# A change to a kernel

A Trainium2 kernel in raw Bass. Each change is traced through the code before it is run; then its result is given, and at the end why.

## The inputs

From the reference program:

~~~python
kernel_name = 'mk_early_fusion_d4_tok_img256_r4_555438'
~~~

The reference program's inputs, by name, type and shape:

~~~text
x: float32 [4, 1, 128, 512]
txt: float32 [4, 512, 64]
L0_tok_W: float32 [64, 64]
L0_tok_b: float32 [64]
L0_tok_pos_embed: float32 [1, 1024, 64]
L0_attn_Wq: float32 [64, 64]
L0_attn_bq: float32 [64]
L0_attn_Wk: float32 [64, 64]
L0_attn_bk: float32 [64]
L0_attn_Wv: float32 [64, 64]
L0_attn_bv: float32 [64]
L0_ffn_Wr: float32 [64, 8]
L0_ffn_br: float32 [8]
L0_ffn_W1: float32 [8, 64, 128]
L0_ffn_b1: float32 [8, 128]
L0_ffn_W2: float32 [8, 128, 64]
L0_ffn_b2: float32 [8, 64]
L0_ffn_gamma: float32 [64]
L0_ffn_beta: float32 [64]
L1_attn_w_qkv: float32 [192, 64]
L1_attn_b_qkv: float32 [192]
L1_attn_w_proj: float32 [64, 64]
L1_attn_b_proj: float32 [64]
L1_ffn_route_id: int32 [64]
L1_ffn_Wi: float32 [128, 64]
L1_ffn_bi: float32 [128]
L1_ffn_Wr: float32 [2, 16, 128, 128]
L1_ffn_br: float32 [2, 16, 128]
L1_ffn_Ws: float32 [2, 1, 128, 128]
L1_ffn_bs: float32 [2, 1, 128]
L1_ffn_Wo: float32 [64, 128]
L1_ffn_bo: float32 [64]
L2_attn_W: float32 [64, 64]
L2_attn_b: float32 [64]
L2_ffn_router_w: float32 [32, 64]
L2_ffn_router_b: float32 [32]
L2_ffn_W1: float32 [32, 64, 16]
L2_ffn_b1: float32 [32, 16]
L2_ffn_W2: float32 [32, 16, 64]
L2_ffn_b2: float32 [32, 64]
L3_attn_ln_gamma: float32 [64]
L3_attn_ln_beta: float32 [64]
L3_attn_Wq: float32 [64, 64]
L3_attn_bq: float32 [64]
L3_attn_Wk: float32 [64, 64]
L3_attn_bk: float32 [64]
L3_attn_Wv: float32 [64, 64]
L3_attn_bv: float32 [64]
L3_attn_Wpos: float32 [64, 64]
L3_attn_u_bias: float32 [4, 16]
L3_attn_v_bias: float32 [4, 16]
L3_attn_Wout: float32 [64, 64]
L3_attn_bout: float32 [64]
L3_ffn_ln1_w: float32 [64]
L3_ffn_ln2_w: float32 [64]
L3_ffn_wq: float32 [64, 64]
L3_ffn_wk: float32 [32, 64]
L3_ffn_wv: float32 [32, 64]
L3_ffn_wo: float32 [64, 64]
L3_ffn_router_w: float32 [8, 64]
L3_ffn_w1: float32 [8, 170, 64]
L3_ffn_w2: float32 [8, 64, 170]
L3_ffn_w3: float32 [8, 170, 64]
~~~

## The kernel

This version passes the check below. Parts that the changes do not touch are left out, as marked.

~~~python
import concourse.bass as bass
from concourse import mybir
from contextlib import ExitStack
import numpy as np
# ... lines 5 to 10 stand in the diff
B, D, P = 4, 64, 128
NP_, NT = 1024, 512
S = NP_ + NT
T = S // P
TP = NP_ // P
NB = S // 512
# ... lines 17 to 22 left out
HEADS, DH = 4, 16
E3, HC3 = 8, 85
TOPK = 64
# ... lines 26 to 28 left out
NEG = -4e30
# ... lines 30 to 32 left out
SIGNALS = {
# ... lines 34 to 58 left out
    "attn3a": {"queries_alone": 24, "probs_ready": 24, "pt_by_act": 48, "scores_ready": 24, "side_ready": 24,
        "pt_psum": 72, "ctx_ready": 24, "vec_step": 48, "side_read": 24, "max_ready": 24, "pt_by_vec": 24,
        "ctx_copied": 24},
    "rel3b": {"pool_step": 6, "rot_used": 6, "qv_ready": 6, "content_ready": 6, "q_psum": 6, "k_psum": 6,
        "rot_psum": 6, "k_copied": 6, "rot_ready": 6},
# ... lines 64 to 80 stand in the diff
        ("wr0", 65, E0), ("w1_0", 65, E0 * F0), ("w2_0", P, E0 * D), ("b2_0", P, E0 * D), ("gamma0", P, D), ("beta0", P, D),
        ("q1", 65, D), ("k1", 65, D), ("v1", 65, D), ("proj1", 65, D),
        ("wi1", 65, HID1), ("ws1", P, 2 * HID1), ("bs1", P, 2), ("wo1", P, D), ("bo1", P, D),
        ("w2a", 65, D), ("rw2", 65, E2), ("w1_2", P, C2 * P), ("w2_2", P, C2 * D), ("b2_2", P, D),
# ... lines 85 to 93 stand in the diff
for _name, _rows, _cols in const_layout():
    CONST_AT[_name] = (_rows, _at, _cols)
# ... lines 96 to 101 stand in the diff
        names = ["phase_left", "res_free"] + sorted({n for p in SIGNALS.values() for n in p})
# ... lines 103 to 109 left out
        return sum(SIGNALS[p].get(name, 0) for p in phases[:phases.index(phase)])
    def ended(self, phase):
        return (self.phases(phase).index(phase) + 1) * ENGINES
    def end_pass(self, eng, passes):
        eng.drain().then_inc(self.pass_ended, 1)
# ... lines 115 to 124 left out
class Phase:
    def __init__(self, ledger, name):
        self.led, self.name, self.mine = ledger, name, {}
    def mark(self, name):
        self.mine[name] = self.mine.get(name, 0) + 1
        seen = self.led.seen.setdefault(self.name, {})
        seen[name] = seen.get(name, 0) + 1
        return self.led.sems[name], 1
    def after(self, name, k):
        return self.led.sems[name], self.led.before(self.name, name) + k
    def own(self, name):
        return self.after(name, self.mine[name])
    def leave(self, eng):
        eng.drain().then_inc(self.led.sems["phase_left"], 1)
        eng.wait_ge(self.led.sems["phase_left"], self.led.ended(self.name))
PLAN = [
    ["embed", "attn0", "mean0"],
    ["route0"],
    ["moe0", "qkv1", "attn1", "moe1", "sim2", "attn2", "moe2", "rel3a", "attn3a", "rel3b", "attn3b",
# ... lines 144 to 159 stand in the diff
        sq = sb("sq", [P, T, D])
        ctxt = sb("ctxt", [P, T, D])
        res = sb("res", [P, T, D])
        v = sb("v", [P, T, D])
        hall = sb("hall", [P, B, T * D])
        xt = sb("xt", [P, S])
# ... lines 166 to 176 stand in the diff
        rowsum = sb("rowsum", [P, 48])
        qz = sb("qz", [P, HEADS, 2, P])
        rinv = sb("rinv", [P, 48])
# ... lines 180 to 195 left out
        ps = ctx.enter_context(nc.psum_tensor("ps", [P, 8, 512], F32))
        xp = qup[0:65, 0, 0:NP_]
        txt_in = qup[:, 1, 0:(T - TP) * D].rearrange("p (t d) -> p t d", d=D)
        prob = big[:, 0:2 * S].rearrange("p (s n) -> p s n", s=2)
# ... lines 200 to 207 left out
        qt = qlo[:, 0, :]
        kt = qlo[:, 1, :]
# ... lines 210 to 217 stand in the diff
        xx = big[:, 4608:4608 + T * P].rearrange("p (t r d) -> p t r d", r=2, d=D)
        def K(name):
            rows, at, cols = CONST_AT[name]
            return cst[0:rows, at:at + cols]
# ... lines 222 to 228 stand in the diff
        cand_left = spare[:, n_cand:2 * n_cand]
# ... lines 230 to 234 left out
        led = Ledger(nc, ctx)
        def dsem(name):
            return ctx.enter_context(nc.semaphore(name))
        consts_in = dsem("consts_in")
        patches_in = dsem("patches_in")
# ... lines 240 to 246 stand in the diff
                eng.wait_ge(*ph.own("vec_step"))
            return link
        def pool_chain(ph, pool):
            def link(ins):
                ins.then_inc(*ph.mark("pool_step"))
                pool.wait_ge(*ph.own("pool_step"))
# ... lines 253 to 257 left out
        def norm_vec(ph, dve, src, dst, n, centre=True, eps=LN_EPS):
# ... lines 259 to 288 left out
                nc.gpsimd.tensor_tensor(st[:, 4, t], st[:, 3, t], K("half")[:, t], ALU.pow).then_inc(*ph.mark("rstd_ready"))
# ... lines 290 to 293 left out
        def ready_vec(ph, dve, name="normed"):
            nc.vector.tensor_copy(st[:, 15, 0:1], st[:, 4, 0:1]).then_inc(*ph.mark(name))
        def transpose_pe(ph, src, banks, width=D):
# ... lines 297 to 300 left out
        def transpose_act(ph, act, dst, banks, n0=0, width=D):
# ... lines 302 to 304 left out
        def rows_pe(ph, w, src, banks, name, n=D):
# ... lines 306 to 357 left out
        def stack_act(ph, act):
            transpose_act(ph, act, xt, [0, 1, 2])
            for i, (hd, j, w) in enumerate(stack_blocks()):
                act.wait_ge(*ph.after("stack_psum", i + 1))
                nc.scalar.activation((q_stack, k_stack)[w][:, hd, 512 * j:512 * (j + 1)].bitcast(F32R), ps[:, 3 + i % 5, :],
                                     ACT.Identity, scale=(float(32 ** -0.5), 1.0)[w]).then_inc(*ph.mark("high_ready"))
        def stack_vec(ph, dve):
            for i, (hd, j, w) in enumerate(stack_blocks()):
                dve.wait_ge(*ph.after("high_ready", i + 1))
                for a, b in (((64, 128),), ((32, 64), (96, 128)))[w]:
                    part = (q_stack, k_stack)[w][a:b, hd, 512 * j:512 * (j + 1)]
                    ins = nc.vector.scalar_tensor_tensor(part.bitcast(F32R), ps[a:b, 3 + i % 5, :],
                                                         (float(32 ** -0.5), 1.0)[w], part, ALU.mult, ALU.subtract)
                ins.then_inc(*ph.mark("low_ready"))
            for i in range(2):
# ... lines 373 to 379 stand in the diff
            return sum(groups(kind, q) for _, q in units_of(kind)[:u])
        def slot_of(kind, u):
            return 0 if kind == "attn2" else u % 2
# ... lines 383 to 399 stand in the diff
            link = pool_chain(ph, pool)
            for u, (hd, q) in enumerate(units_of(kind)):
                slot, rows = head_rows(kind, hd)
                if u >= 2:
                    pool.wait_ge(*ph.after("side_ready" if kind.startswith("attn3") else "scores_ready", u - 1))
                src = qlo[rows, hd % 2, :] if kind.startswith("attn3") else qt[rows, :]
                nc.gpsimd.tensor_copy(qz[rows, slot, u % 2, :], src[:, q * P:(q + 1) * P]).then_inc(*ph.mark("queries_alone"))
                pool.wait_ge(*ph.own("queries_alone"))
        def attn_pe(ph, pe, kind):
            units = units_of(kind)
            def scores(u, j):
# ... lines 411 to 415 left out
                bank = ps[:, 3 * (u % 2) + j, :]
# ... lines 417 to 513 left out
            eng.wait_ge(*ph.after("pt_psum", before_groups(kind, u) + g + 1))
# ... lines 515 to 517 left out
        def attn_act(ph, act, kind):
            units = units_of(kind)
            def exps(u):
                q = units[u][1]
                n = tiles(kind, q) * P
                if kind == "attn2":
                    act.wait_ge(*ph.after("sparse_ready", u + 1))
                    src, bias = sparse, 0.0
                else:
                    act.wait_ge(*ph.after("max_ready", u + 1))
                    src = ps[:, 3 * (u % 2):3 * (u % 2) + NB, :].rearrange("p b n -> p (b n)")[:, 0:n]
                    bias = negmax[:, u:u + 1]
                if kind == "attn2" and u >= 1:
# ... lines 531 to 538 stand in the diff
                if u >= 2:
                    act.wait_ge(*ph.after("sparse_ready", u - 1))
                nc.scalar.copy(row_copy[u % 2], ps[:, 3 * (u % 2):3 * (u % 2) + NB, :].rearrange("p b n -> p (b n)"))\
                    .then_inc(*ph.mark("row_copied"))
            if kind == "attn2":
                copy_row(0)
                copy_row(1)
            else:
                exps(0)
            for u in range(len(units)):
                if kind == "attn2":
                    if u + 2 < len(units):
                        copy_row(u + 2)
                    exps(u)
                for g in range(groups(kind, units[u][1])):
                    if copier(kind, g) == "pt_by_act":
                        copy_group(ph, act, kind, u, g, nc.scalar.copy)
                    if g == 0 and u + 1 < len(units) and kind != "attn2" and not kind.startswith("attn3"):
                        exps(u + 1)
                if u + 1 < len(units) and kind.startswith("attn3"):
                    exps(u + 1)
        def attn_vec(ph, dve, kind, dest):
# ... lines 561 to 576 left out
            def place_side(u):
                hd, q = units[u]
                flat = ps[:, 3 * (u % 2):3 * (u % 2) + NB, :].rearrange("p b n -> p (b n)")
                dve.wait_ge(*ph.after("scores_ready", u + 1))
# ... lines 581 to 586 left out
                dve.wait_ge(*ph.own("side_read"))
            def maxima(u):
                hd, q = units[u]
                n = tiles(kind, q) * P
# ... lines 591 to 599 stand in the diff
                    def beside(step):
                        if ahead and step == 4:
# ... lines 602 to 605 left out
                    src = cand[u % 2]
                    for r in range(TOPK // 8):
                        nc.vector.max(top8[:, r, :], src).then_inc(*ph.mark("vec_step"))
                        k = ph.mine["vec_step"]
                        beside(2 * r)
                        dve.wait_ge(*ph.after("vec_step", k))
                        nc.vector.match_replace(cand_left, top8[:, r, :], src, -4.0).then_inc(*ph.mark("vec_step"))
# ... lines 613 to 615 left out
                        src = cand_left
# ... lines 617 to 627 left out
                    with dve.If(any_row > 0):
                        src = row
                        for r in range(TOPK // 8):
                            nc.vector.max(top8[:, r, :], src)
                            dve.drain()
                            nc.vector.match_replace(sparse, top8[:, r, :], src, -4.0)
                            dve.drain()
                            src = sparse
                        nc.vector.scalar_tensor_tensor(sparse, sparse, -3.0, row, ALU.is_lt, ALU.mult)
# ... lines 637 to 649 stand in the diff
                    candidates(0, i)
                dve.wait_ge(*ph.own("cand_step"))
# ... lines 652 to 656 left out
            for u in range(len(units)):
# ... lines 658 to 670 left out
                dve.wait_ge(*ph.after("probs_ready", u + 1))
# ... lines 672 to 677 stand in the diff
            def put(u, hd, q, o, r):
                return nc.vector.tensor_scalar(ctxt[:, q, w * hd:w * hd + w], o, r, None, ALU.mult)
            return put
# ... lines 681 to 693 left out
        def _(sp):
# ... lines 695 to 701 stand in the diff
            sp.dma_start(kup[0:D, 0, :], pe_up).then_inc(consts_in, 16)
            sp.dma_start(kup[0:D, 1, :], pe_up).then_inc(consts_in, 16)
            def load_tokens(b):
                sp.dma_start(xp, patches[bass.ds(b, 1), :, :].rearrange("a p n -> (a p) n")).then_inc(patches_in, 16)
                sp.dma_start(txt_in, txt[bass.ds(b, 1), :, :].rearrange("a (t p) d -> (a p) t d", p=P)).then_inc(patches_in, 16)
# ... lines 707 to 740 left out
        def _(pool):
# ... lines 742 to 754 left out
            with pool.Fori(0, B) as b:
# ... lines 756 to 771 left out
                nc.gpsimd.tensor_tensor(st[:, 4, :], st[:, 3, :], K("half")[:, T:2 * T], ALU.pow).then_inc(*ph.mark("rstd_ready"))
# ... lines 773 to 777 left out
                for half, name in enumerate(("rel3a", "rel3b")):
# ... lines 779 to 786 left out
                    for i in range(2 * NB):
# ... lines 788 to 794 left out
                        pool.wait_ge(*ph.own("rot_used"))
                    ph.leave(pool)
                    ph = Phase(led, "attn3" + "ab"[half])
                    attn_pool(ph, pool, "attn3" + "ab"[half])
                    ph.leave(pool)
# ... lines 800 to 817 stand in the diff
                led.end_pass(pool, b + (B + 2))
        @block.scalar
        def _(act):
# ... lines 821 to 837 left out
            with act.Fori(0, B) as b:
# ... lines 839 to 886 left out
                for half, name in enumerate(("rel3a", "rel3b")):
# ... lines 888 to 891 left out
                    for i in range(2 * NB):
                        s, j = i // NB, i % NB
                        hd = 2 * half + s
                        bank, cols = 4 * (i % 2), slice(512 * j, 512 * (j + 1))
# ... lines 896 to 898 left out
                        nc.scalar.activation(qv[0:DH, i % 2, :], ps[0:DH, bank, :], ACT.Identity,
                                             bias=bias3[0:DH, hd:hd + 1], scale=0.125).then_inc(*ph.mark("qv_ready"))
                        if half == 0 and i == 0:
                            act.wait_ge(*ph.after("upper_cleared", 1))
                        for content in (qlo, qup):
                            ins = nc.scalar.activation(content[64:80, s, cols], ps[64:80, bank, :], ACT.Identity,
                                                       bias=bias3[64:80, hd:hd + 1], scale=0.125)
# ... lines 906 to 908 left out
                    attn_act(ph, act, "attn3" + "ab"[half])
                    ph.leave(act)
# ... lines 911 to 921 stand in the diff
                transpose_act(ph, act, xt, [0, 1, 2], n0=NB)
                for j in range(NB):
                    nc.scalar.copy(x_high[:, 512 * j:512 * (j + 1)].bitcast(F32R), ps[:, j, :]).then_inc(*ph.mark("high_ready"))
                act.wait_ge(*ph.after("exp_in", 1))
                nc.scalar.activation(lg[:, 1, :], lg[:, 0, :], ACT.Exp).then_inc(*ph.mark("exp_out"))
# ... lines 927 to 931 left out
                ph.leave(act)
# ... lines 933 to 941 stand in the diff
                ins.then_inc(*ph.mark("emb_psum"))
# ... lines 943 to 948 left out
                pe.wait_ge(*ph.after("normed", 1))
# ... lines 950 to 958 left out
            with pe.Fori(0, B) as b:
# ... lines 960 to 1091 left out
                pe.wait_ge(*ph.after("xt_copied", NB))
                rows_pe(ph, W("wout3"), xt, [3, 4], "proj_psum")
                pe.wait_ge(*ph.after("normed", 1))
# ... lines 1095 to 1114 stand in the diff
                pe.wait_ge(*ph.after("xt_copied", NB))
                rows_pe(ph, W("wo4"), xt, [3, 4], "proj_psum")
                pe.wait_ge(*ph.after("normed", 1))
                transpose_pe(ph, xx.rearrange("p t r d -> p t (r d)"), [0, 1, 2], width=P)
                pe.wait_ge(*ph.after("xt_copied", 2 * NB))
# ... lines 1120 to 1134 left out
                for n in range(NB * E3):
                    j, e = n // E3, n % E3
                    for c in range(2):
# ... lines 1138 to 1142 left out
                        for k, name in enumerate(("gate_psum", "up_psum")):
                            at = (k * E3 * 2 + 2 * e + c) * HC3
# ... lines 1145 to 1155 left out
        def _(dve):
# ... lines 1157 to 1163 stand in the diff
            nc.vector.tensor_copy(experts[0:D, :].bitcast(F32R), experts_in[0:D, :])
            for rows in (xt[D:P, :], mean_t[D:P, :], w1s[D:P, :, :], klo[D:P, :, :], kup[D:P, :, :], qz[:, :, :, :]):
                nc.vector.memset(rows, 0.0)
            nc.vector.drain()
# ... lines 1168 to 1229 left out
            with dve.Fori(0, B) as b:
# ... lines 1231 to 1287 left out
                nc.vector.tensor_reduce(st[:, 3, :], sq[:, :, :], AX.X, ALU.add).then_inc(*ph.mark("var_ready"))
# ... lines 1289 to 1353 left out
                for i in range(2):
                    dve.wait_ge(*ph.after("proj_psum", i + 1))
                    link(nc.vector.tensor_tensor(h[:, 6 * i:6 * i + 6, :], rows_bank([3, 4], i), h[:, 6 * i:6 * i + 6, :], ALU.add))
                norm_vec(ph, dve, h[:, :, :], y[:, :, :], 1)
# ... lines 1358 to 1375 stand in the diff
                for i in range(2):
                    dve.wait_ge(*ph.after("proj_psum", i + 1))
                    ins = nc.vector.tensor_tensor(y[:, 6 * i:6 * i + 6, :], rows_bank([3, 4], i), y[:, 6 * i:6 * i + 6, :], ALU.add)
                ins.then_inc(*ph.mark("proj_read"))
                dve.wait_ge(*ph.own("proj_read"))
                norm_vec(ph, dve, y[:, :, :], x[:, :, :], 1, centre=False, eps=RMS_EPS)
                for half in range(2):
                    link(nc.vector.tensor_tensor(xx[:, :, half, :], x[:, :, :], per_token(K("rms2")), ALU.mult))
                ready_vec(ph, dve)
                link(nc.vector.tensor_tensor(y[:, :, :], y[:, :, :], h[:, :, :], ALU.add))
                for j in range(NB):
                    cols = slice(512 * j, 512 * (j + 1))
# ... lines 1388 to 1438 left out
                        mix(n // E3 - 1)
# ... lines 1440 to 1445 stand in the diff
    i = np.arange(P)
    c["ident"] = np.eye(P)
# ... lines 1448 to 1468 left out
    for hd in range(HEADS):
# ... lines 1470 to 1507 left out
    for hd in range(HEADS):
# ... lines 1509 to 1522 left out
    turned = np.concatenate([np.arange(DH // 2, DH), np.arange(DH // 2)])
# ... lines 1524 to 1535 left out
    for name, (rows, at, cols) in CONST_AT.items():
        assert c[name].shape == (rows, cols), (name, c[name].shape)
        part = c[name]
# ... lines 1539 to 1557 left out
~~~

## The check

Each version is built for the chip and then run in the instruction-level simulator with its race detector on. The run must end, and the outputs must be finite and agree with the reference within bounds. A version can fail by a data race, a semaphore race, a deadlock, NaN or inf, wrong values, a read of memory that it has not written, or a refusal by the build. The simulator fills memory that was never written with NaN and refuses most reads of bytes that still belong to an earlier tile.

## Change 1, to the kernel above

~~~diff
--- before.py
+++ after.py
@@ -5,6 +5,7 @@
 F32 = mybir.dt.float32
 I32 = mybir.dt.int32
 F32R = mybir.dt.float32r
+BF16 = mybir.dt.bfloat16
 ALU = mybir.AluOpType
 ACT = mybir.ActivationFunctionType
 AX = mybir.AxisListType
@@ -64,17 +65,19 @@
     "attn3b": {"queries_alone": 24, "probs_ready": 24, "pt_by_act": 48, "scores_ready": 24, "side_ready": 24,
         "pt_psum": 72, "ctx_ready": 24, "vec_step": 48, "side_read": 24, "max_ready": 24, "pt_by_vec": 24,
         "ctx_copied": 24},
-    "rope4": {"rstd_ready": 4, "rope_used": 6, "xt_copied": 6, "xt_psum": 6, "proj_psum": 2, "v_psum": 1,
-        "rope_psum": 6, "vec_step": 21, "var_ready": 4, "normed": 1, "rope_ready": 6},
-    "attn4": {"queries_alone": 48, "probs_ready": 48, "pt_by_act": 48, "scores_ready": 48, "pt_psum": 96,
-        "ctx_ready": 48, "vec_step": 144, "max_ready": 48, "ctx_copied": 48, "pt_by_vec": 48},
+    "rope4": {"rstd_ready": 4, "xt_copied": 6, "xt_psum": 6, "proj_psum": 2, "qkv_psum": 3, "turned_ready": 3,
+        "high_ready": 3, "low_ready": 3, "spread_ready": 3, "stack_psum": 18, "stack_by_act": 9, "stack_by_vec": 9, "rows_cleared": 4,
+        "vec_step": 24, "var_ready": 4, "normed": 1},
+    "attn4": {"part_ready": 64, "part_read": 64, "shift_ready": 3, "shift_psum": 3, "shift_by_act": 6, "shift_by_vec": 6,
+        "cross_psum": 96, "cross_done": 96, "sums_ready": 3, "sums_copied": 3, "turn_psum": 3, "ctx_written": 3,
+        "vec_step": 7},
     "moe4": {"rstd_ready": 2, "xt_copied": 6, "high_ready": 3, "exp_out": 1, "silu_ready": 48, "xt_psum": 6,
         "proj_psum": 2, "logit_psum": 1, "gate_psum": 48, "up_psum": 48, "down_psum": 24, "proj_read": 1,
         "vec_step": 54, "var_ready": 2, "normed": 1, "low_ready": 3, "exp_in": 1, "gated": 48, "mixed": 12},
 }
 def const_layout():
     return [
-        ("ident", P, P), ("mask_low", P, P), ("mask_line", P, P + 1), ("mask_future", P, P), ("neg", P, 1),
+        ("ident", P, P), ("mask_low", P, P), ("mask_line", P, P + 1),
         ("mean", P, P), ("half", P, 2 * T), ("iota8", P, 8), ("iota32", P, 32),
         ("tok_w", 65, D), ("pos", P, TP * D),
         ("q0", 65, D), ("k0", 65, D), ("v0", 65, D),
@@ -85,9 +88,10 @@
         ("gamma3", P, D), ("beta3", P, D), ("wq3", 64, HEADS * 80), ("bq3", 80, HEADS), ("uv3", 80, HEADS),
         ("v3", 65, D), ("wk3", 65, HEADS * DH), ("wpos3", DH, HEADS * 2 * D), ("wout3", 65, D),
         ("rot_c", 64, S), ("rot_s", 64, S),
-        ("rms1", P, D), ("rms2", P, D), ("wq4", 64, 2 * P), ("wk4", 64, 2 * P), ("wv4", 64, 32), ("wo4", 64, D),
-        ("rope_c", P, S), ("rope_s", P, S),
+        ("rms1", P, D), ("rms2", P, D), ("wo4", 64, D),
         ("rt4", 64, E3), ("w2_4", HC3, E3 * 2 * D), ("w1_4", P, E3 * 2 * HC3), ("w3_4", P, E3 * 2 * HC3),
+        ("rope_c", P, S), ("rope_s", P, S), ("wq4", 64, 2 * P), ("wk4", 64, 2 * P), ("wv4", 64, 32),
+        ("mask_future", P, P), ("neg", P, 1),
     ]
 CONST_AT = {}
 _at = 0
@@ -96,6 +100,7 @@
     _at += _cols
 CONST_COLS = _at
 EXPERT_AT = CONST_AT["w1_4"][1]
+SETUP_AT = CONST_AT["rope_c"][1]
 class Ledger:
     def __init__(self, nc, ctx):
         self.nc, self.seen = nc, {}
@@ -144,16 +149,16 @@
      "rope4", "attn4", "moe4"],
 ]
 def units_of(kind):
-    heads = {"attn0": [0], "attn1": [0, 1], "attn2": [0], "attn3a": [0, 1], "attn3b": [2, 3], "attn4": [0, 1, 2, 3]}[kind]
+    heads = {"attn0": [0], "attn1": [0, 1], "attn2": [0], "attn3a": [0, 1], "attn3b": [2, 3]}[kind]
     return [(h, q) for h in heads for q in range(T)]
 def build(nc, consts, patches, txt, route, w_route, pe_low, pe_up, out):
     with ExitStack() as ctx:
         def sb(name, shape, dt=F32):
             return ctx.enter_context(nc.sbuf_tensor(name, shape, dt))
         cst = sb("cst", [P, EXPERT_AT])
-        with nc.sbuf_tensor("experts_in", [P, CONST_COLS - EXPERT_AT], F32) as experts_in:
+        with nc.sbuf_tensor("experts_in", [P, SETUP_AT - EXPERT_AT], F32) as experts_in:
             pass
-        experts = sb("experts", [P, CONST_COLS - EXPERT_AT])
+        experts = sb("experts", [P, SETUP_AT - EXPERT_AT])
         h = sb("h", [P, T, D])
         x = sb("x", [P, T, D])
         y = sb("y", [P, T, D])
@@ -166,11 +171,18 @@
         with nc.sbuf_tensor("qlo", [P, 2, S], F32) as qlo, nc.sbuf_tensor("qup", [P, 2, S], F32) as qup:
             pass
         q_stack = sb("q_stack", [P, 2, S])
+        q_more = sb("q_more", [P, 2, S])
         k_stack = sb("k_stack", [P, 2, S])
         x_high, x_low = q_stack[:, 0, :], q_stack[:, 1, :]
         klo = sb("klo", [P, 2, S])
         kup = sb("kup", [P, 2, S])
         big = sb("big", [P, 4 * S])
+        setup_in = big
+        rope_t = sb("rope_t", [P, 2, T, DH])
+        w_qkv4 = sb("w_qkv4", [P, P])
+        row_max = sb("row_max", [P, 2, 16])
+        ident_b = sb("ident_b", [P, P], BF16)
+        future_b = sb("future_b", [P, P], BF16)
         rw = sb("rw", [P, 2, NG, HID1 + 1])
         st = sb("st", [P, 16, T])
         negmax = sb("negmax", [P, 48])
@@ -210,8 +222,12 @@
         qv = big[:, 0:2 * 512].rearrange("p (s n) -> p s n", s=2)
         rt1 = big[0:D, 1024:2048].rearrange("p (s n) -> p s n", s=2)
         rt2 = big[0:D, 2048:3072].rearrange("p (s n) -> p s n", s=2)
-        rp1 = big[:, 0:S]
-        rp2 = big[:, S:2 * S]
+        turned = big[:, 0:T * 96].rearrange("p (t e d) -> p t e d", e=6, d=DH)
+        crossed = big[:, T * 96:(T + 4) * 96].rearrange("p (t e d) -> p t e d", e=6, d=DH)
+        halves = big[:, (T + 4) * 96:(5 * T + 4) * 96].rearrange("p (t e w d) -> p t e w d", e=6, w=4, d=DH)
+        weight = big[:, 0:8 * 512].rearrange("p (s n) -> p s n", s=8)
+        sums = big[:, 8 * 512:9 * 512]
+        shift = sq[:, 0:8, :].rearrange("p (t u) d -> p t (u d)", u=2)
         sg = big[0:HC3, 0:1024].rearrange("p (s n) -> p s n", s=2)
         hh = big[0:HC3, 1024:1024 + 2048].rearrange("p (s c n) -> p s c n", s=2, c=2)
         moe_w = big[:, 4096:4096 + 512]
@@ -222,7 +238,9 @@
         def W(name):
             _, at, cols = CONST_AT[name]
             return cst[:, at:at + cols]
+        STACK_BANKS = (0, 1, 2, 3, 7)
         ident = K("ident")
+        v4 = v[:, :, :].rearrange("p t (g d) -> p t g d", g=2)
         wsi = K("ws1").rearrange("p (l n) -> p l n", l=2)
         spare = ctxt[:, :, :].rearrange("p t d -> p (t d)")
         n_cand = CHUNKS * PER_CHUNK
@@ -240,7 +258,9 @@
         route_in = dsem("route_in")
         weights_in = dsem("weights_in")
         stored = dsem("stored")
-        CONST_DMAS = 16 * 7
+        tables_psum = dsem("tables_psum")
+        tables_copied = dsem("tables_copied")
+        CONST_DMAS = 16 * 8
         def chain(ph, eng):
             def link(ins):
                 ins.then_inc(*ph.mark("vec_step"))
@@ -373,7 +393,7 @@
                 dve.wait_ge(*ph.after("v_psum", i + 1))
                 nc.vector.tensor_copy(v[:, 6 * i:6 * i + 6, :], rows_bank([1, 2], i))
         def tiles(kind, q):
-            return q + 1 if kind == "attn4" else T
+            return T
         def groups(kind, q):
             return -(-tiles(kind, q) // 4)
         def before_groups(kind, u):
@@ -383,17 +403,17 @@
         def early(kind):
             return kind in ("attn0", "attn1")
         def copier(kind, g):
-            return "pt_by_vec" if kind != "attn2" and (g == 1 or (g == 2 and kind == "attn4")) else "pt_by_act"
+            return "pt_by_vec" if kind != "attn2" and g == 1 else "pt_by_act"
         def copied(kind, u, g):
             name = copier(kind, g)
             last = sum(copier(kind, i) == name for i in range(g + 1))
             return name, last + sum(copier(kind, i) == name for _, q in units_of(kind)[:u] for i in range(groups(kind, q)))
         def context_of(kind, hd):
-            w, at = {"attn0": (D, 0), "attn1": (32, 32 * hd), "attn2": (D, 0), "attn4": (DH, DH * (hd // 2))}.get(
+            w, at = {"attn0": (D, 0), "attn1": (32, 32 * hd), "attn2": (D, 0)}.get(
                 kind, (DH, DH * hd))
             return ps[:, 7, 448 + at:448 + at + w]
         def alone(kind):
-            return kind == "attn4" or kind.startswith("attn3")
+            return kind.startswith("attn3")
         def head_rows(kind, hd):
             return (2, slice(64, 80)) if kind.startswith("attn3") else (hd, slice(32 * hd, 32 * hd + 32))
         def attn_pool(ph, pool, kind):
@@ -531,8 +551,7 @@
                     act.wait_ge(*ph.after("pt_psum", before_groups(kind, u)))
                 elif u >= 2:
                     act.wait_ge(*ph.after("pt_psum", before_groups(kind, u - 1)))
-                scale = 0.25 if kind == "attn4" else 1.0
-                nc.scalar.activation(prob[:, slot_of(kind, u), 0:n], src, ACT.Exp, bias=bias, scale=scale,
+                nc.scalar.activation(prob[:, slot_of(kind, u), 0:n], src, ACT.Exp, bias=bias,
                                      accum_out=rowsum[:, u:u + 1]).then_inc(*ph.mark("probs_ready"))
             def copy_row(u):
                 act.wait_ge(*ph.after("scores_ready", u + 1))
@@ -591,9 +610,6 @@
                 flat = ps[:, 3 * (u % 2):3 * (u % 2) + NB, :].rearrange("p b n -> p (b n)")
                 if kind != "attn2":
                     dve.wait_ge(*ph.after("scores_ready", u + 1))
-                if kind == "attn4":
-                    link(nc.vector.copy_predicated(flat[:, q * P:(q + 1) * P], K("mask_future").bitcast(I32),
-                                                   K("neg").to_broadcast([P, P])))
                 if kind == "attn2":
                     row, cand_c = row_copy[u % 2], cand[u % 2].rearrange("p (c k) -> p c k", c=CHUNKS)
                     ahead = u + 1 < len(units)
@@ -637,13 +653,8 @@
                         dve.drain()
                     nc.vector.tensor_copy(limit, last).then_inc(*ph.mark("sparse_ready"))
                     return
-                if kind == "attn4":
-                    link(nc.vector.tensor_reduce(st[:, 14, u % T:u % T + 1], flat[:, 0:n], AX.X, ALU.max, negate=True))
-                    nc.vector.tensor_scalar(negmax[:, u:u + 1], st[:, 14, u % T:u % T + 1], 0.25, None, ALU.mult)\
-                        .then_inc(*ph.mark("max_ready"))
-                else:
-                    nc.vector.tensor_reduce(negmax[:, u:u + 1], flat[:, 0:n], AX.X, ALU.max, negate=True)\
-                        .then_inc(*ph.mark("max_ready"))
+                nc.vector.tensor_reduce(negmax[:, u:u + 1], flat[:, 0:n], AX.X, ALU.max, negate=True)\
+                    .then_inc(*ph.mark("max_ready"))
             if kind == "attn2":
                 dve.wait_ge(*ph.after("row_copied", 1))
                 for i in range(CAND_OPS):
@@ -672,6 +683,154 @@
                 link(nc.vector.reciprocal(rinv[:, u:u + 1], rowsum[:, u:u + 1]))
                 dve.wait_ge(*ph.after("ctx_ready", u + 1))
                 dest(u, hd, q, context_of(kind, hd), rinv[:, u:u + 1]).then_inc(*ph.mark("ctx_copied"))
+        def q4(e):
+            return (q_stack, q_more)[e // 2][:, e % 2, :]
+        def k4(g):
+            return k_stack[:, g, :]
+        def parts4(jb):
+            return [(hd, 4 * jb + i, lo, min(lo + 8, 4 * jb + i + 1))
+                    for i in range(4) for hd in range(HEADS) for lo in range(0, 4 * jb + i + 1, 8)]
+        def parts_before(jb):
+            return sum(len(parts4(i)) for i in range(jb))
+        def steps4(jb):
+            return 4 * (jb + 1)
+        def cross_before(jb):
+            return sum(HEADS * steps4(i) for i in range(jb))
+        def reach(jb, kt):
+            return max(0, kt - 4 * jb) * P
+        def causal_pe(ph, pe):
+            def part(jb, i):
+                hd, q, lo, hi = parts4(jb)[i]
+                n = parts_before(jb) + i
+                if n >= 2:
+                    pe.wait_ge(*ph.after("part_read", n - 1))
+                for j in range(lo, hi, 4):
+                    end = min(j + 4, hi)
+                    bank = ps[:, 2 * (n % 2) + (j - lo) // 4, 0:(end - j) * P]
+                    last = end == q + 1
+                    ins = nc.tensor.matmul(bank, q4(hd)[0:66, q * P:(q + 1) * P].bitcast(F32R),
+                                           k4(hd // 2)[0:66, j * P:end * P].bitcast(F32R), start=True, stop=not last,
+                                           skip_group_check=True)
+                    if last:
+                        ins = nc.tensor.matmul(bank[:, (q - j) * P:(q - j + 1) * P], ident_b[:, :], future_b[:, :],
+                                               start=False, stop=True, skip_group_check=True)
+                ins.then_inc(*ph.mark("part_ready"))
+            def shifts(jb):
+                pe.wait_ge(*ph.after("shift_ready", jb + 1))
+                if jb >= 1:
+                    pe.wait_ge(*ph.after("ctx_written", jb))
+                for i in range(4):
+                    ins = nc.tensor.matmul(ps[:, 4, i * P:(i + 1) * P], shift[:, i, :], ident, start=True, stop=True)
+                ins.then_inc(*ph.mark("shift_psum"))
+            def cross(jb, kt, hd):
+                n = cross_before(jb) + HEADS * kt + hd
+                off = reach(jb, kt)
+                if kt == 0 and hd == 0:
+                    pe.wait_ge(*ph.after("shift_by_act", 2 * (jb + 1)))
+                    pe.wait_ge(*ph.after("shift_by_vec", 2 * (jb + 1)))
+                if n >= 2:
+                    pe.wait_ge(*ph.after("cross_done", n - 1))
+                bank = ps[:, 5 + n % 2, :]
+                edge = kt >= 4 * jb
+                ins = nc.tensor.matmul(bank[:, off:512], k4(hd // 2)[0:66, kt * P:(kt + 1) * P].bitcast(F32R),
+                                       q4(hd)[0:66, 512 * jb + off:512 * (jb + 1)].bitcast(F32R), start=True, stop=not edge,
+                                       skip_group_check=True)
+                if edge:
+                    ins = nc.tensor.matmul(bank[:, off:off + P], future_b[:, :], ident_b[:, :], start=False, stop=True,
+                                           skip_group_check=True)
+                ins.then_inc(*ph.mark("cross_psum"))
+            def weigh(jb, kt):
+                n = cross_before(jb) + HEADS * kt
+                off = reach(jb, kt)
+                if kt == 0 and jb >= 1:
+                    pe.wait_ge(*ph.after("sums_copied", jb))
+                pe.wait_ge(*ph.after("cross_done", n + HEADS))
+                for hd in range(HEADS):
+                    ins = nc.tensor.matmul(ps[32 * hd:32 * hd + 32, 7, off:512], v4[:, kt, hd // 2, :],
+                                           weight[:, (n + hd) % 8, off:512], start=(kt == 0), stop=(kt == steps4(jb) - 1))
+                if kt == steps4(jb) - 1:
+                    ins.then_inc(*ph.mark("sums_ready"))
+            def turn_back(jb):
+                pe.wait_ge(*ph.after("sums_copied", jb + 1))
+                if jb + 1 < NB:
+                    pe.wait_ge(*ph.after("shift_by_act", 2 * (jb + 2)))
+                    pe.wait_ge(*ph.after("shift_by_vec", 2 * (jb + 2)))
+                for i in range(4):
+                    ins = nc.tensor.transpose(ps[:, 4, i * P:(i + 1) * P], sums[:, i * P:(i + 1) * P], ident)
+                ins.then_inc(*ph.mark("turn_psum"))
+            for i in range(len(parts4(0))):
+                part(0, i)
+            shifts(0)
+            for jb in range(NB):
+                ahead = len(parts4(jb + 1)) if jb + 1 < NB else 0
+                for kt in range(steps4(jb)):
+                    for hd in range(HEADS):
+                        cross(jb, kt, hd)
+                    if kt == 0 and jb > 0:
+                        turn_back(jb - 1)
+                    for i in range(ahead * kt // steps4(jb), ahead * (kt + 1) // steps4(jb)):
+                        part(jb + 1, i)
+                    if kt > 0:
+                        weigh(jb, kt - 1)
+                weigh(jb, steps4(jb) - 1)
+                if jb + 1 < NB:
+                    shifts(jb + 1)
+            turn_back(NB - 1)
+        def causal_act(ph, act):
+            def shift_rows(jb):
+                act.wait_ge(*ph.after("shift_psum", jb + 1))
+                for hd in (0, 1):
+                    nc.scalar.copy(q4(hd)[64:66, 512 * jb:512 * (jb + 1)].bitcast(F32R), ps[32 * hd:32 * hd + 2, 4, :])\
+                        .then_inc(*ph.mark("shift_by_act"))
+            shift_rows(0)
+            for jb in range(NB):
+                for kt in range(steps4(jb)):
+                    off = reach(jb, kt)
+                    for hd in range(HEADS):
+                        n = cross_before(jb) + HEADS * kt + hd
+                        act.wait_ge(*ph.after("cross_psum", n + 1))
+                        nc.scalar.activation(weight[:, n % 8, off:512], ps[:, 5 + n % 2, off:512], ACT.Exp)\
+                            .then_inc(*ph.mark("cross_done"))
+                if jb + 1 < NB:
+                    shift_rows(jb + 1)
+                act.wait_ge(*ph.after("sums_ready", jb + 1))
+                if jb >= 1:
+                    act.wait_ge(*ph.after("turn_psum", jb))
+                nc.scalar.copy(sums, ps[:, 7, :]).then_inc(*ph.mark("sums_copied"))
+        def causal_vec(ph, dve):
+            link = chain(ph, dve)
+            def give(jb):
+                dve.wait_ge(*ph.after("turn_psum", jb + 1))
+                out4 = ps[:, 4, :].rearrange("p (t e d) -> p t e d", t=4, e=HEADS)
+                scale = rinv[:, 0:16].rearrange("p (t e) -> p t e", e=HEADS)
+                link(nc.vector.reciprocal(scale, out4[:, :, :, DH]))
+                nc.vector.tensor_tensor(ctxt[:, 4 * jb:4 * jb + 4, :].rearrange("p t (e d) -> p t e d", e=HEADS),
+                                        out4[:, :, :, 0:DH], scale.unsqueeze(3).to_broadcast([P, 4, HEADS, DH]), ALU.mult)\
+                    .then_inc(*ph.mark("ctx_written"))
+            for jb in range(NB):
+                for i, (hd, q, lo, hi) in enumerate(parts4(jb)):
+                    n = parts_before(jb) + i
+                    dve.wait_ge(*ph.after("part_ready", n + 1))
+                    unit = 4 * (q % 4) + hd
+                    src = ps[:, 2 * (n % 2):2 * (n % 2) + 2, :].rearrange("p b n -> p (b n)")[:, 0:(hi - lo) * P]
+                    ins = nc.vector.tensor_reduce(row_max[:, lo // 8, unit:unit + 1], src, AX.X, ALU.max)
+                    ins.then_inc(*ph.mark("part_read"))
+                dve.wait_ge(*ph.own("part_read"))
+                if 4 * jb + 1 > 8 - 1:
+                    link(nc.vector.tensor_tensor(row_max[:, 0, :], row_max[:, 0, :], row_max[:, 1, :], ALU.max))
+                if jb >= 1:
+                    dve.wait_ge(*ph.after("shift_psum", jb))
+                pair = shift[:, :, :].rearrange("p t (e c) -> p (t e) c", e=HEADS)
+                link(nc.vector.tensor_scalar(pair[:, :, 0].bitcast(F32R), row_max[:, 0, :], -1.0, None, ALU.mult))
+                nc.vector.scalar_tensor_tensor(pair[:, :, 1].bitcast(F32R), row_max[:, 0, :], -1.0, pair[:, :, 0],
+                                               ALU.mult, ALU.subtract).then_inc(*ph.mark("shift_ready"))
+                dve.wait_ge(*ph.after("shift_psum", jb + 1))
+                for hd in (2, 3):
+                    nc.vector.tensor_copy(q4(hd)[64:66, 512 * jb:512 * (jb + 1)].bitcast(F32R), ps[32 * hd:32 * hd + 2, 4, :])\
+                        .then_inc(*ph.mark("shift_by_vec"))
+                if jb >= 1:
+                    give(jb - 1)
+            give(NB - 1)
         def add_to_h(u, hd, q, o, r):
             return nc.vector.scalar_tensor_tensor(h[:, q, :], o, r, h[:, q, :], ALU.mult, ALU.add)
         def to_ctxt(w):
@@ -695,7 +854,8 @@
             half = EXPERT_AT // 2
             sp.dma_start(cst[:, 0:half], consts[:, 0:half]).then_inc(consts_in, 16)
             sp.dma_start(cst[:, half:EXPERT_AT], consts[:, half:EXPERT_AT]).then_inc(consts_in, 16)
-            sp.dma_start(experts_in[:, :], consts[:, EXPERT_AT:CONST_COLS]).then_inc(consts_in, 16)
+            sp.dma_start(experts_in[:, :], consts[:, EXPERT_AT:SETUP_AT]).then_inc(consts_in, 16)
+            sp.dma_start(setup_in[:, 0:CONST_COLS - SETUP_AT], consts[:, SETUP_AT:CONST_COLS]).then_inc(consts_in, 16)
             sp.dma_start(route_sb[:, :], route).then_inc(route_in, 16)
             for s in range(2):
                 sp.dma_start(klo[0:D, s, :], pe_low).then_inc(consts_in, 16)
@@ -800,18 +960,20 @@
                 ph = Phase(led, "rope4")
                 norm_pool(ph, pool, 1)
                 norm_pool(ph, pool, 2)
-                for i in range(2 * NB):
-                    j = i // 2
-                    dst = (qt, kt)[i % 2]
-                    cols = slice(512 * j, 512 * (j + 1))
-                    pool.wait_ge(*ph.after("rope_ready", i + 1))
-                    nc.gpsimd.tensor_tensor(dst[:, cols], rp1[:, (i % 2) * 512:(i % 2) * 512 + 512],
-                                            rp2[:, (i % 2) * 512:(i % 2) * 512 + 512], ALU.add).then_inc(*ph.mark("rope_used"))
-                    pool.wait_ge(*ph.own("rope_used"))
+                for rows, what in ((q_stack[64:66, :, :], 0.0), (q_more[64:66, :, :], 0.0), (k_stack[64:66, :, :], 1.0),
+                                   (v4[:, :, :, DH:DH + 1], 1.0)):
+                    nc.gpsimd.memset(rows, what).then_inc(*ph.mark("rows_cleared"))
+                    pool.wait_ge(*ph.own("rows_cleared"))
+                for j in range(NB):
+                    ts = slice(4 * j, 4 * j + 4)
+                    pool.wait_ge(*ph.after("low_ready", j + 1))
+                    nc.gpsimd.tensor_copy(halves[:, ts, 0:HEADS, 2:4, :].rearrange("p t e w d -> p t e (w d)"),
+                                          halves[:, ts, 0:HEADS, 0:2, :].rearrange("p t e w d -> p t e (w d)"))
+                    nc.gpsimd.tensor_copy(halves[:, ts, HEADS:6, 2, :], halves[:, ts, HEADS:6, 1, :])
+                    nc.gpsimd.tensor_copy(halves[:, ts, HEADS:6, 3, :], halves[:, ts, HEADS:6, 0, :])\
+                        .then_inc(*ph.mark("spread_ready"))
                 ph.leave(pool)
-                ph = Phase(led, "attn4")
-                attn_pool(ph, pool, "attn4")
-                ph.leave(pool)
+                Phase(led, "attn4").leave(pool)
                 ph = Phase(led, "moe4")
                 norm_pool(ph, pool, 1)
                 ph.leave(pool)
@@ -911,11 +1073,19 @@
                 ph = Phase(led, "rope4")
                 transpose_act(ph, act, xt, [0, 1, 2])
                 transpose_act(ph, act, xt, [0, 1, 2], n0=NB)
-                act.wait_ge(*ph.after("v_psum", 1))
-                nc.scalar.copy(v[:, :, 0:32], ps[:, 3, 0:T * 32].rearrange("p (t d) -> p t d", d=32))
+                for j in range(NB):
+                    act.wait_ge(*ph.after("turned_ready", j + 1))
+                    nc.scalar.copy(halves[:, 4 * j:4 * j + 4, :, 0, :].bitcast(F32R), turned[:, 4 * j:4 * j + 4, :, :])\
+                        .then_inc(*ph.mark("high_ready"))
+                for i in range(0, 6 * NB, 2):
+                    j, e = i // 6, i % 6
+                    act.wait_ge(*ph.after("stack_psum", i + 1))
+                    dst = q4(e) if e < HEADS else k4(e - HEADS)
+                    nc.scalar.activation(dst[0:64, 512 * j:512 * (j + 1)].bitcast(F32R), ps[0:64, STACK_BANKS[i % 5], :],
+                                         ACT.Identity, scale=0.25 if e < HEADS else 1.0).then_inc(*ph.mark("stack_by_act"))
                 ph.leave(act)
                 ph = Phase(led, "attn4")
-                attn_act(ph, act, "attn4")
+                causal_act(ph, act)
                 ph.leave(act)
                 ph = Phase(led, "moe4")
                 transpose_act(ph, act, xt, [0, 1, 2])
@@ -933,9 +1103,15 @@
                 led.end_pass(act, b + (B + 2))
         @block.tensor
         def _(pe):
+            pe.wait_ge(consts_in, CONST_DMAS)
+            for k in range(2):
+                for t in range(T):
+                    ins = nc.tensor.transpose(ps[:, 1 + k, t * DH:(t + 1) * DH], setup_in[0:DH, k * S + t * P:k * S + (t + 1) * P],
+                                              ident[0:DH, 0:DH])
+            ins.then_inc(tables_psum, 1)
+            pe.wait_ge(tables_copied, 1)
             with pe.Fori(0, B) as b:
                 ph = Phase(led, "embed")
-                pe.wait_ge(consts_in, CONST_DMAS)
                 pe.wait_ge(patches_in, 32 * (b + 1))
                 for t in range(TP):
                     ins = nc.tensor.matmul(ps[:, 0, t * D:(t + 1) * D], xp[:, t * P:(t + 1) * P], K("tok_w"), start=True, stop=True)
@@ -1095,20 +1271,24 @@
                 transpose_pe(ph, x, [0, 1, 2])
                 pe.wait_ge(*ph.after("xt_copied", 2 * NB))
                 for t in range(T):
-                    ins = nc.tensor.matmul(ps[:, 3, t * 32:(t + 1) * 32], xt[:, t * P:(t + 1) * P], W("wv4"), start=True, stop=True)
-                ins.then_inc(*ph.mark("v_psum"))
-                for i in range(2 * NB):
-                    j, w = i // 2, ("wq4", "wk4")[i % 2]
-                    bank = 4 + 2 * (i % 2)
-                    if i >= 2:
-                        pe.wait_ge(*ph.after("rope_ready", i - 1))
-                    for r in range(2):
-                        ins = nc.tensor.matmul(ps[:, bank + r, :], W(w)[:, r * P:(r + 1) * P], xt[:, 512 * j:512 * (j + 1)],
-                                               start=True, stop=True)
-                    ins.then_inc(*ph.mark("rope_psum"))
+                    ins = nc.tensor.matmul(ps[:, 4 + t // 4, (t % 4) * P:(t % 4 + 1) * P], xt[:, t * P:(t + 1) * P], w_qkv4[:, :],
+                                           start=True, stop=True)
+                    if t % 4 == 3:
+                        ins.then_inc(*ph.mark("qkv_psum"))
+                for i in range(6 * NB):
+                    j, e = i // 6, i % 6
+                    if e == 0:
+                        pe.wait_ge(*ph.after("spread_ready", j + 1))
+                    if i >= 5:
+                        k = i - 5
+                        pe.wait_ge(*ph.after(("stack_by_act", "stack_by_vec")[k % 2], k // 2 + 1))
+                    for t in range(4):
+                        ins = nc.tensor.transpose(ps[0:64, STACK_BANKS[i % 5], t * P:(t + 1) * P],
+                                                  halves[:, 4 * j + t, e, :, :].rearrange("p w d -> p (w d)"), ident)
+                    ins.then_inc(*ph.mark("stack_psum"))
                 ph.leave(pe)
                 ph = Phase(led, "attn4")
-                attn_pe(ph, pe, "attn4")
+                causal_pe(ph, pe)
                 ph.leave(pe)
                 ph = Phase(led, "moe4")
                 transpose_pe(ph, ctxt, [0, 1, 2])
@@ -1157,7 +1337,20 @@
             dve.wait_ge(consts_in, CONST_DMAS)
             for layer in range(2):
                 nc.vector.tensor_tensor(wsi[:, layer, :], wsi[:, layer, :], ident, ALU.add)
-            rough = big[:, 0:CONST_COLS - EXPERT_AT]
+            nc.vector.memset(w_qkv4[:, :], 0.0)
+            nc.vector.tensor_copy(ident_b[:, :], ident)
+            nc.vector.tensor_scalar(future_b[:, :], setup_in[:, 2 * S + 544:2 * S + 544 + P].bitcast(I32), NEG, None, ALU.mult)
+            nc.vector.drain()
+            at = 2 * S
+            for n, (heads, step, to) in enumerate(((HEADS, 1, 0), (2, 2, 64))):
+                w = setup_in[0:64, at + 256 * n:at + 256 * n + P].rearrange("p (e z) -> p e z", z=32 * step)
+                nc.vector.tensor_copy(w_qkv4[0:64, to:to + DH * heads].rearrange("p (e d) -> p e d", d=DH), w[:, :, 0:DH])
+            nc.vector.tensor_copy(w_qkv4[0:64, 96:P], setup_in[0:64, at + 512:at + 544])
+            dve.wait_ge(tables_psum, 1)
+            for k in range(2):
+                nc.vector.tensor_copy(rope_t[:, k, :, :], ps[:, 1 + k, 0:T * DH].rearrange("p (t d) -> p t d", d=DH))
+            dve.drain().then_inc(tables_copied, 1)
+            rough = big[:, 0:SETUP_AT - EXPERT_AT]
             nc.vector.tensor_copy(rough.bitcast(F32R), experts_in[:, :])
             nc.vector.drain()
             nc.vector.tensor_tensor(experts[D:P, :].bitcast(F32R), experts_in[D:P, :], rough[D:P, :], ALU.subtract)
@@ -1358,18 +1551,38 @@
                 norm_vec(ph, dve, y[:, :, :], x[:, :, :], 2, centre=False, eps=RMS_EPS)
                 link(nc.vector.tensor_tensor(x[:, :, :], x[:, :, :], per_token(K("rms1")), ALU.mult))
                 ready_vec(ph, dve)
-                for i in range(2 * NB):
-                    j = i // 2
-                    bank, o, cols = 4 + 2 * (i % 2), (i % 2) * 512, slice(512 * j, 512 * (j + 1))
-                    dve.wait_ge(*ph.after("rope_psum", i + 1))
-                    if i >= 2:
-                        dve.wait_ge(*ph.after("rope_used", i - 1))
-                    nc.vector.tensor_tensor(rp1[:, o:o + 512], ps[:, bank, :], K("rope_c")[:, cols], ALU.mult)
-                    nc.vector.tensor_tensor(rp2[:, o:o + 512], ps[:, bank + 1, :], K("rope_s")[:, cols], ALU.mult)\
-                        .then_inc(*ph.mark("rope_ready"))
+                dve.wait_ge(*ph.after("rows_cleared", 4))
+                for j in range(NB):
+                    ts = slice(4 * j, 4 * j + 4)
+                    dve.wait_ge(*ph.after("qkv_psum", j + 1))
+                    rows = ps[:, 4 + j, :].rearrange("p (t e d) -> p t e d", t=4, d=DH)
+                    both = [P, 4, 6, DH]
+                    if j >= 1:
+                        dve.wait_ge(*ph.after("turned_ready", j))
+                    nc.vector.tensor_tensor(turned[:, ts, :, :], rows[:, :, 0:6, :],
+                                            rope_t[:, 0, ts, :].unsqueeze(2).to_broadcast(both), ALU.mult)
+                    half = DH // 2
+                    for a in (0, half):
+                        o = half - a
+                        nc.vector.tensor_tensor(crossed[:, :, :, a:a + half], rows[:, :, 0:6, o:o + half],
+                                                rope_t[:, 1, ts, a:a + half].unsqueeze(2).to_broadcast([P, 4, 6, half]), ALU.mult)
+                    link(nc.vector.tensor_copy(v4[:, ts, :, 0:DH], rows[:, :, 6:8, :]))
+                    nc.vector.tensor_tensor(turned[:, ts, :, :], turned[:, ts, :, :], crossed[:, :, :, :], ALU.add)\
+                        .then_inc(*ph.mark("turned_ready"))
+                for j in range(NB):
+                    ts = slice(4 * j, 4 * j + 4)
+                    dve.wait_ge(*ph.after("high_ready", j + 1))
+                    nc.vector.tensor_tensor(halves[:, ts, :, 1, :].bitcast(F32R), turned[:, ts, :, :], halves[:, ts, :, 0, :],
+                                            ALU.subtract).then_inc(*ph.mark("low_ready"))
+                for i in range(1, 6 * NB, 2):
+                    j, e = i // 6, i % 6
+                    dve.wait_ge(*ph.after("stack_psum", i + 1))
+                    dst = q4(e) if e < HEADS else k4(e - HEADS)
+                    nc.vector.tensor_scalar(dst[0:64, 512 * j:512 * (j + 1)].bitcast(F32R), ps[0:64, STACK_BANKS[i % 5], :],
+                                            0.25 if e < HEADS else 1.0, None, ALU.mult).then_inc(*ph.mark("stack_by_vec"))
                 ph.leave(dve)
                 ph = Phase(led, "attn4")
-                attn_vec(ph, dve, "attn4", to_ctxt(DH))
+                causal_vec(ph, dve)
                 ph.leave(dve)
                 ph = Phase(led, "moe4")
                 link = chain(ph, dve)
@@ -1440,6 +1653,9 @@
                 mix(NB - 1)
                 ph.leave(dve)
                 led.end_pass(dve, b + (B + 2))
+        assert all(led.seen.get(p, {}) == SIGNALS[p] for p in SIGNALS), [
+            (p, n, SIGNALS[p].get(n), led.seen.get(p, {}).get(n)) for p in SIGNALS
+            for n in {*SIGNALS[p], *led.seen.get(p, {})} if SIGNALS[p].get(n) != led.seen.get(p, {}).get(n)]
         return led
 def _tables():
     c = {}
~~~

### Trace

1. The hunks in order.
- Adds `BF16`. `SIGNALS` for rope4 and attn4 are replaced, and `const_layout` is reordered so that rope, wq4, wk4, wv4, mask_future and neg lie behind `SETUP_AT`.
- `units_of` drops attn4. `experts_in` and `experts` end at `SETUP_AT`.
- `q_more` takes the freed place of `qup`, `k_stack` moves, `setup_in = big`, and `rope_t`, `w_qkv4`, `row_max`, `ident_b`, `future_b` are new.
- New views of `big`: `turned`, `crossed`, `halves`, `weight`, `sums`. `shift` lies in `sq`, and `v4` in `v`.
- New semaphores `tables_psum` and `tables_copied`; `CONST_DMAS` becomes 16 * 8.
- The attn4 branches leave the shared attention code. New `causal_pe`, `causal_act`, `causal_vec` use banks 0-3 (parts), 4 (shift and turn), 5-6 (cross) and 7 (sums).
- SP gains one DMA. Pool, ACT, PE and DVE get new rope4 bodies. PE and DVE get setup code. An assert compares the marks with `SIGNALS`.

2. Setup sizes. `SETUP_AT` onwards holds 1536 + 1536 + 256 + 256 + 32 + 128 + 1 = 3745 columns, inside `big` at 6144. The DMAs on `consts_in` are two halves of `cst`, experts, setup, two into `klo` and two into `kup`: 8, as the constant says. Offset 2S + 544 is mask_future: 256 + 256 + 32 = 544. `experts` keeps 2 * 1360 = 2720 columns.

3. Space. `cst` loses 3745 * 4 = 14980 bytes per partition. Gains: one more [2, 1536] buffer 12288, `rope_t` 1536, `w_qkv4` 512, `row_max` 128, and the two bf16 tiles 512, together 14976. The change is 4 bytes less before any rounding. The full total cannot be formed, since lines 180 to 195 are left out.

4. Setup order. Does `rough`, which is `big`, overwrite `setup_in` while PE still reads it? PE waits `consts_in`, transposes into banks 1 and 2, and increments `tables_psum`. DVE waits for that, copies to `rope_t`, and `dve.drain().then_inc(tables_copied, 1)` stands before `rough` is written. PE waits `tables_copied` before the loop reuses those banks. The memset of `w_qkv4` is followed by a drain before its copies. Closed. The encoding of the mask that `.bitcast(I32)` reads is set in left-out lines.

5. rope4 buffers. `turned` is columns 0-1151, `crossed` 1152-1535, `halves` 1536-6143: disjoint and within 6144. For j = 0, DVE writes `turned` and `crossed`, links on the copy into `v4` (a wait behind both writes in a strict FIFO), then adds. At j = 1 it waits `turned_ready` 1 before writing `crossed` again. ACT writes w = 0, DVE w = 1 after `high_ready`, and Pool fills w = 2, 3 after `low_ready`. The transposes wait `spread_ready`. The products are hh, ll, hl, lh. Banks (0, 1, 2, 3, 7): i = 5 waits `stack_by_act` 1, i = 6 waits `stack_by_vec` 1, and i = 17 has k = 12, `stack_by_act` 7. Closed.

6. Is `q_more` hit by the next token load? `xp` and `txt_in` lie in `qup`, whose bytes are now `q_more`. The old rope4 and attn4 used only `qlo`. When SP calls `load_tokens(b + 1)` is in left-out lines, so this stays open and carries little weight.

7. Counts. Parts: jb = 0 gives 16, jb = 1 gives 16, jb = 2 gives 4 * 4 * 2 = 32, total 64. Cross: 4 * (4 + 8 + 12) = 96. `vec_step` in attn4: three `tensor_scalar`, one combined max (only jb = 2, 9 > 7) and three reciprocals, 7. rope4 has 9 + 9 copies and 18 transposes. The visible counts match the assert.

8. attn4 operands. ident_b with future_b adds the bf16 mask onto the F32R scores with `start=False`, after a `start=True` in the same bank, so by the Trainium skill's page "PSUM — Partial Sum Buffer" it accumulates where the bits are set. The four `weigh` outputs start at partitions 0, 32, 64, 96, separate quadrants, so each `start=(kt == 0)` clears only its own. Rows 64:66 of q are zeroed and those of k set to 1 by Pool. The memsets write plain F32 to bytes later read as F32R; the Trainium skill does not say whether that is refused. `weigh` changes its column range without `skip_group_check`; the Trainium skill does not say what that check does either.

9. PE program order in attn4, with every `after` count relative to the phase. It issues parts 0-15 of jb = 0, then `shifts(0)`, which waits `shift_ready` 1 and skips the `ctx_written` wait. DVE reduces the 16 parts, marks `shift_ready`, and waits `shift_psum` 1. PE marks it. ACT and DVE each write two shift copies. The cross loop for jb = 0 runs kt = 0..3 with four heads. n = 2 waits `cross_done` 1, and `weigh(0, 0)` waits `cross_done` 4, all of whose producers are already issued. Parts of jb = 1 are interleaved, 4 per kt; DVE is past its jb = 0 body and reduces them. `weigh(0, 3)` marks `sums_ready` 1.

10. Next on PE, still in the jb = 0 trip: `if jb + 1 < NB: shifts(jb + 1)`, so `shifts(1)`. It waits `shift_ready` 2, which DVE can give after the 16 parts of jb = 1. Then `if jb >= 1: pe.wait_ge(*ph.after("ctx_written", jb))` waits for `ctx_written` 1.

11. Who supplies `ctx_written` 1? Only `give` marks it, and the first call is `give(0)`. On DVE that call stands at the end of the jb = 1 body, behind `dve.wait_ge(*ph.after("shift_psum", jb + 1))`, which is `shift_psum` 2. That increment is the last matmul of `shifts(1)`, which stands behind the wait of step 10. PE and DVE therefore wait on each other.

12. Is there another way out? `give(0)` also begins with `dve.wait_ge(*ph.after("turn_psum", jb + 1))`, `turn_psum` 1. `turn_back(0)` is reached only at `if kt == 0 and jb > 0: turn_back(jb - 1)`, in the jb = 1 trip, after `shifts(1)`. So PE alone also blocks its own producer. Could the semaphore already be higher? `before` sums the earlier phases exactly, and `give` exists only in attn4 with three marks, so at this point it holds the base value. The waits are unconditional and the first batch pass reaches them.

13. The other engines. ACT finishes 16 exponentials of jb = 0, then `shift_rows(1)` waits `shift_psum` 2, which never comes; `sums_copied` 1 stands behind it too. Pool and SP sit at later phase waits.

14. Weighing. The stop in attn4 of the first pass is certain on every schedule: `shifts(1)` needs `ctx_written` 1, and its only producer needs both `shift_psum` 2 and `turn_psum` 1, each issued later on PE. Ahead of it could come a build refusal (space within a few bytes, F32R memsets), the group check or a token load racing with `q_more`, none shown by printed lines. The forecast is a hang.

Verdict before the run: it deadlocks (chance of passing: 3 in 100).

### Result

The version deadlocked.

~~~text
DeadlockException: Deadlock detected!
simulate(): machine quiescent with 45 timeline(s) still parked — deadlock:
  core 0 I-1203: parked on SemWait { wait: SyncWait { sync_type: semaphore, id: 100, ant_name: Some("phase_left"), wait_mode: sem_ge_imm, wait_value: Some(52), wait_reg: None }, receive_overhead_ns: 8 }
  core 0 I-12647: parked on SemWait { wait: SyncWait { sync_type: semaphore, id: 153, ant_name: Some("shift_psum"), wait_mode: sem_ge_imm, wait_value: Some(2), wait_reg: None }, receive_overhead_ns: 7 }
  core 0 I-13206: parked on SemWait { wait: SyncWait { sync_type: semaphore, id: 100, ant_name: Some("phase_left"), wait_mode: sem_ge_imm, wait_value: Some(56), wait_reg: None }, receive_overhead_ns: 0 }
[cut]
~~~

## Trying a fix

Steps 10 to 12 found it: `I-12647` is parked on `shift_psum` 2, the increment that `shifts(1)` withholds while it waits for `ctx_written` 1. Bank 4 needs `ctx_written` `jb - 1`, from `jb = 2` on. `turn_back(2)` needs `ctx_written` 2, which no line awaits. The message is cut.

~~~diff
--- before.py
+++ after.py
@@ -718,6 +718,6 @@
             def shifts(jb):
                 pe.wait_ge(*ph.after("shift_ready", jb + 1))
-                if jb >= 1:
-                    pe.wait_ge(*ph.after("ctx_written", jb))
+                if jb >= 2:
+                    pe.wait_ge(*ph.after("ctx_written", jb - 1))
                 for i in range(4):
                     ins = nc.tensor.matmul(ps[:, 4, i * P:(i + 1) * P], shift[:, i, :], ident, start=True, stop=True)
@@ -756,4 +756,6 @@
                     pe.wait_ge(*ph.after("shift_by_act", 2 * (jb + 2)))
                     pe.wait_ge(*ph.after("shift_by_vec", 2 * (jb + 2)))
+                else:
+                    pe.wait_ge(*ph.after("ctx_written", jb))
                 for i in range(4):
                     ins = nc.tensor.transpose(ps[:, 4, i * P:(i + 1) * P], sums[:, i * P:(i + 1) * P], ident)
~~~

Bank 4 now runs `shifts(0)`, `shifts(1)`, `turn_back(0)`, `shifts(2)`, `turn_back(1)`, `turn_back(2)`, each behind the readers of the contents before it. `give(0)` needs `shifts(1)` and `turn_back(0)`, both issued before `shifts(2)`, and `give(1)` needs `shifts(2)` and `turn_back(1)`, both issued before `turn_back(2)`, so no cycle remains. Marks and space do not change. What stays open is whether a left-out token load meets `q_more`, and whether the numbers hold in the phases after the stop. A pass is likely. Chance of passing: 82 in 100.

The patched version passed the check.

The pass confirms that the stop is gone and that the new order runs clean in the simulator (the patched version was not run on a chip). The patch cures the fault and gives up no part of the change. No run tested the second hunk alone. "which no line awaits" is false: the failing `shifts(2)` awaits `ctx_written` 2, before `turn_back(2)`, though that wait could never be met.

## Why change 1 failed

The rule is in the code: a wait cannot be met by an increment that stands behind that same wait. Before the change attn4 ran through the shared `attn_pe`, and no bank 4 was passed between `shifts` and `turn_back`. The waits and increments act on the chip's semaphores, so a chip would be expected to hang as well (not run there).

The trace in hindsight. The forecast of a hang was right, and steps 10 to 12 decided it. Step 7 is loose in "rope4 has 9 + 9 copies and 18 transposes": there are 18 `stack_psum` marks with four transposes each, 72 in all; the assert's counts are unaffected. Step 13's "Pool and SP sit at later phase waits" rests, for SP, on left-out lines. The trace stopped at jb = 1 and did not follow the later uses of bank 4: `shifts(2)` would block in the same way, and once its wait is lowered to `ctx_written` 1, nothing else holds `turn_back(2)` back until `give(1)` has read the bank. The result shows the build went through, so the doubts over space and the F32R memsets did not stop it. The token load against `q_more` is settled by the patched version's pass, as far as the simulator goes.

To carry over. When a pipelined kernel reuses one PSUM bank for two purposes, write out the issuing engine's order of both uses and check that neither the reader that a reuse wait names, nor any wait ahead of that reader on its own engine, needs an increment that the issuing engine gives only after the reuse wait. Check also that each later overwrite of the bank, the last trip included, is ordered after the preceding reader, by its own wait or by an earlier one.
